# A change to a kernel

A Trainium2 kernel in raw Bass. Each change is traced through the code before it is run; then its result is given, and at the end why.

## The inputs

The reference program's inputs, by name, type and shape:

~~~text
L0_attn_x: float32 [8, 256, 128]
L0_attn_Wq: float32 [128, 128]
L0_attn_Wk: float32 [128, 128]
L0_attn_Wv: float32 [128, 128]
L0_attn_Wo: float32 [128, 128]
L0_attn_lq1: float32 [8]
L0_attn_lk1: float32 [8]
L0_attn_lq2: float32 [8]
L0_attn_lk2: float32 [8]
L0_ffn_Wr: float32 [128, 8]
L0_ffn_br: float32 [8]
L0_ffn_W1: float32 [8, 128, 512]
L0_ffn_b1: float32 [8, 512]
L0_ffn_g1: float32 [8, 512]
L0_ffn_be1: float32 [8, 512]
L0_ffn_W2: float32 [8, 512, 128]
L0_ffn_b2: float32 [8, 128]
L0_ffn_g2: float32 [8, 128]
L0_ffn_be2: float32 [8, 128]
~~~

## The kernel

This version passes the check below. Parts that the changes do not touch are left out, as marked.

~~~python
from contextlib import ExitStack
import math
import concourse.bass as bass
from concourse import mybir
F32 = mybir.dt.float32
BF16 = mybir.dt.bfloat16
I32 = mybir.dt.int32
U32 = mybir.dt.uint32
ALU = mybir.AluOpType
ACT = mybir.ActivationFunctionType
X = mybir.AxisListType.X
P = 128
BATCH, SEQ, DIM = 8, 256, 128
TOK = BATCH * SEQ
TT = TOK // P
NE, TOPK, FF = 8, 2, 512
FC = FF // P
SLOT_TILES = TOPK * TOK // P + NE - 1
EPS = 1e-5
BIG = 3.0e38
HEADS, HD, SUB = 8, 8, 16
VD = DIM // HEADS
# ... lines 23 to 29 stand in the diff
    def __call__(self, ins):
        ins.then_inc(self.sem, 1)
        self.n += 1
        self.eng.wait_ge(self.sem, self.n)
class LoopSteps:
    def __init__(self, eng, sem):
        self.eng, self.sem, self.base, self.n = eng, sem, 0, 0
    def start(self, base):
        self.base, self.n = base, 0
    def __call__(self, ins):
        ins.then_inc(self.sem, 1)
        self.n += 1
        self.eng.wait_ge(self.sem, self.base + self.n)
def build(nc, x, Wq, Wk, Wv, Wo, lq1, lk1, lq2, lk2, Wr, br, W1, b1, g1, be1, W2, b2, g2, be2, out, stages=("f1", "at", "f2")):
    with ExitStack() as ctx:
        def sb(name, shape, dt=F32):
            return ctx.enter_context(nc.sbuf_tensor(name, shape, dt))
        def sem(name):
            return ctx.enter_context(nc.semaphore(name))
        bank = [ctx.enter_context(nc.psum_tensor(f"bank{i}", [P, 512], F32)) for i in range(3)]
        quad = ctx.enter_context(nc.psum_tensor("quad", [P, 4, 512], F32))
        bank += [quad[:, i, :] for i in range(4)]
        bank.append(ctx.enter_context(nc.psum_tensor("bank7", [P, 512], F32)))
        xn_dram = nc.dram_tensor("xn_scratch", [TOK, DIM], F32).ap()
        y_dram = nc.dram_tensor("y_scratch", [SLOT_TILES * P, DIM], F32).ap()
        xs = sb("xs", [P, TT, DIM])
        xn = sb("xn", [P, TT, DIM])
# ... lines 57 to 70 left out
        ident = sb("ident", [P, P])
# ... lines 72 to 74 left out
        before = sb("before", [P, P], BF16)
# ... lines 76 to 93 left out
        gate = sb("gate", [P, TOPK, TT])
# ... lines 95 to 99 left out
        tri = sb("tri", [P, NE, NE])
        rank = sb("rank", [P, TT, NE])
        posf = sb("posf", [P, TOPK * TT])
        posi = sb("posi", [P, TOPK * TT], I32)
# ... lines 104 to 110 stand in the diff
        slot_t = sb("slot_t", [P, 40])
        slot_u = sb("slot_u", [P, 40], U32)
        ecmp = sb("ecmp", [1, 40, NE])
        eidf = sb("eidf", [1, 40])
# ... lines 115 to 124 left out
        st2 = sb("st2", [P, 2, 6])
        mv2 = sb("mv2", [P, 2, 2])
        sd2 = sb("sd2", [P, 2, 1])
# ... lines 128 to 134 stand in the diff
        s_ld_w1 = sem("s_ld_w1")
        s_bc = sem("s_bc")
        s_ld_a = sem("s_ld_a")
# ... lines 138 to 151 left out
        ident16 = sb("ident16", [P, P], BF16)
        mask_q = sb("mask_q", [P, P], BF16)
        mask_k = sb("mask_k", [P, P], BF16)
        neg_half = sb("neg_half", [P, 32])
        wrow = sb("wrow", [P, 4, DIM])
        wqkvo = sb("wqkvo", [P, 4, DIM])
# ... lines 158 to 161 left out
        neg_lam = sb("neg_lam", [P, 1])
        ast = sb("ast", [P, 2, 6])
        amv = sb("amv", [P, 2, 2])
        ave = sb("ave", [P, 2])
        ars = sb("ars", [P, 2])
        axn = sb("axn", [P, 2, DIM])
        axT = sb("axT", [P, 2 * P])
        qk = sb("qk", [P, 2, 2, DIM])
        part = sb("part", [P, 3, 2, 2 * DIM], BF16)
        q6 = sb("q6", [P, 2 * SUB, SLOTS, HD], BF16)
        k6 = sb("k6", [P, 2 * SUB, SLOTS, HD], BF16)
        vaug = sb("vaug", [P, 2, HEADS, VD + 1])
        kT = sb("kT", [P, HEADS, 2 * P], BF16)
        qT = sb("qT", [P, HEADS, 2 * P], BF16)
        qmT = sb("qmT", [P, HEADS, 2 * P], BF16)
        mx = sb("mx", [P, 2 * SUB])
        mpart = sb("mpart", [P, 3, 2 * SUB], BF16)
        prob = sb("prob", [P, 2, 2, 3 * P])
        rsum = sb("rsum", [P, 2, SUB])
        ow = sb("ow", [P, 2, SUB, VD])
        od = sb("od", [P, 2, HEADS, VD])
# ... lines 183 to 195 stand in the diff
        def moe_sync(sp, S, last):
            sp.wait_ge(S["xn"], TT)
            sp.dma_start(xn_dram.rearrange("(t p) d -> p t d", p=P), xn[:]).then_inc(S["xnst"], 16)
            def store(n, i, u):
                sp.wait_ge(S["yf"], n + 1)
                sp.dma_start(y_dram[bass.ds(n * P, P), :], yo[:, u, :]).then_inc(S[f"yst{u}"], 16)
            with sp.Fori(0, (SLOT_TILES - 1) // 2) as i:
# ... lines 203 to 210 left out
        def moe_gpsimd(pool, S):
            pool.wait_ge(S["xnst"], 16)
            pool.wait_ge(S["slot"], 1)
            def gather(n, i, u):
                pool.indirect_dma_start(out=xg[:, u, :], out_offset=None, in_=xn_dram,
                                        in_offset=bass.IndirectOffsetOnAxis(ap=slot_u[:, n:n + 1] if isinstance(n, int) else slot_u[:, bass.ds(n, 1)], axis=0)
                                        ).then_inc(S[f"xg{u}"], 16)
            def finish(n, i, u):
                e = pool.value_load(eid[0:1, bass.ds(n, 1)], min_val=0, max_val=NE - 1)
                pool.wait_ge(S["yn"], n + 1)
                if not (isinstance(n, int) and n < 2):
                    pool.wait_ge(S[f"yst{u}"], i * 16)
                pool.tensor_tensor(yo[:, u, :], yn[:, u, :], g2b[:, bass.ds(e * DIM, DIM)], ALU.mult).then_inc(S["lpool"], 1)
                pool.wait_ge(S["lpool"], n + 1)
                pool.tensor_tensor(yo[:, u, :], yo[:, u, :], be2b[:, bass.ds(e * DIM, DIM)], ALU.add).then_inc(S["yf"], 1)
            pool.wait_ge(S["eid"], 1)
            for n in range(4):
                gather(n, 0, n)
            for n in range(SLOT_TILES):
                if n + 4 < SLOT_TILES:
                    pool.wait_ge(S["xTp"], n + 1)
                    gather(n + 4, 0, n % 4)
# ... lines 233 to 248 stand in the diff
            for g in range(4):
                act.wait_ge(S["xnTp"], g + 1)
                if g:
                    act.wait_ge(S["lgp"], g)
                act.copy(xnT[:], bank[g % 2][:].rearrange("p (a b) -> p a b", a=4)).then_inc(S["xnTc"], 1)
            act.wait_ge(S["top"], 1)
            act.activation(gden[:], mw[:], ACT.Exp).then_inc(S["gexp"], 1)
            def copy_xT(m, u):
                act.wait_ge(S["xTp"], m + 1)
                if not (isinstance(m, int) and m < 2):
                    act.wait_ge(S["h"], m - 1)
                act.copy(xT[:, u, :], bank[0][:, 0:P]).then_inc(S["xTc"], 1)
            def relu(m, u):
                act.wait_ge(S["h"], m + 1)
                if not (isinstance(m, int) and m < 2):
                    act.wait_ge(S["hTp"], m - 1)
                    act.wait_ge(S["bn"], m - 1)
                act.activation(hh[:, u, :], bank[1 + u][:], ACT.Relu).then_inc(S["relu"], 1)
# ... lines 267 to 272 left out
            def body(n, u, do_x=True, do_h=True, lag=True):
                act.wait_ge(S["hTp"], n + 1)
                if not (isinstance(n, int) and n < 2):
                    act.wait_ge(S["A"], n - 1)
# ... lines 277 to 286 stand in the diff
            relu(0, 0)
            sqrt1(0, 0)
            body(0, 0, lag=False)
            body(1, 1)
            with act.Fori(1, (SLOT_TILES - 3) // 2) as i:
                for u in range(2):
                    body(i * 2 + u, u)
            for n in range(SLOT_TILES - 3, SLOT_TILES):
                body(n, n % 2, do_x=n + 2 < SLOT_TILES, do_h=n + 1 < SLOT_TILES)
            sqrt2(SLOT_TILES - 1, (SLOT_TILES - 1) % 2)
        def moe_tensor(pe, S, first):
            pe.wait_ge(s_const, NCONST)
            for g in range(4):
# ... lines 300 to 302 left out
                for j in range(4):
                    last = pe.transpose(bank[g % 2][:, j * P:(j + 1) * P], xn[:, 4 * g + j, :], ident[:])
                last.then_inc(S["xnTp"], 1)
                pe.wait_ge(S["xnTc"], g + 1)
                for j in range(4):
                    t = 4 * g + j
                    last = pe.matmul(bank[2][:, t * NE:(t + 1) * NE], xnT[:, j, :], wrs[:], start=True, stop=True)
# ... lines 310 to 318 left out
            for t in range(TT):
                last = pe.matmul(bank[4][:, 0:NE], ones16[:], picked[:, t, :], start=(t == 0), stop=(t == TT - 1))
            last.then_inc(S["rankp"], 1)
            for c in range(TOPK * TT):
                if c % 8 == 0:
                    pe.wait_ge(S["oh"], c // 8 + 1)
                last = pe.matmul(bank[5][:, 0:80], oh_lo[:, c, :], oh_hi[:, c, :, :], start=(c == 0), stop=(c == TOPK * TT - 1))
# ... lines 326 to 380 left out
        def moe_vector(dve, S, step, first):
# ... lines 382 to 397 left out
            for k in range(TOPK):
                src = lg if k == 0 else lg2
# ... lines 400 to 407 left out
            dve.tensor_tensor(mw[:], m12[:, 1, :], m12[:, 0, :], ALU.subtract).then_inc(S["top"], 1)
# ... lines 409 to 412 left out
            step(dve.tensor_tensor(tri[:], e_lt[:], ntile[:, None, :].to_broadcast([P, NE, NE]), ALU.mult))
            step(dve.tensor_reduce(start[:], tri[:], X, ALU.add))
            step(dve.tensor_tensor(end[:], start[:], ntile[:], ALU.add))
            step(dve.scalar_tensor_tensor(rank[:], start[:, None, :].to_broadcast([P, TT, NE]), float(P),
                                          bank[3][:, 0:TT * NE].rearrange("p (a b) -> p a b", b=NE), ALU.mult, ALU.add))
            for k in range(TOPK):
# ... lines 419 to 425 stand in the diff
            for q in range(4):
                c = slice(8 * q, 8 * q + 8)
                step(dve.tensor_tensor(oh_lo[:, c, :], lo_f[:, c, None].to_broadcast([P, 8, P]),
                                       lo_iota[:, None, :].to_broadcast([P, 8, P]), ALU.is_equal))
                step(dve.tensor_tensor(oh_hi[:, c, 1, :], hi_f[:, c, None].to_broadcast([P, 8, 40]),
                                       tile_iota[:, None, :].to_broadcast([P, 8, 40]), ALU.is_equal))
                step(dve.tensor_tensor(oh_hi[:, c, 0, :], oh_hi[:, c, 1, :],
                                       tcol[:, c, None].to_broadcast([P, 8, 40]), ALU.mult))
                dve.tensor_scalar(oh_hi[:, c, 1, :], oh_hi[:, c, 1, :], row_id[:], None, ALU.mult).then_inc(S["oh"], 1)
# ... lines 435 to 444 left out
            dve.tensor_tensor(gate[:, 1, :], gate[:, 0, :], gden[:], ALU.mult).then_inc(S["gate"], 1)
            if first:
                weights_vector(dve, step)
            ls = LoopSteps(dve, S["lstep"])
            PER = 4
# ... lines 450 to 497 left out
            with dve.Fori(2, (SLOT_TILES - 1) // 2) as i:
                for u in range(2):
                    body(i * 2 + u, u)
# ... lines 501 to 646 stand in the diff
            dve.wait_ge(A["lame"], 1)
# ... lines 648 to 718 stand in the diff
            step(dve.tensor_tensor(b1lo[:], b1s[:], b1hi[:, 0, :], ALU.subtract))
            step(dve.tensor_copy(b1hi[:, 1, :], b1lo[:]))
            step(dve.tensor_tensor(b1lo[:], b1lo[:], b1hi[:, 1, :], ALU.subtract))
# ... lines 722 to 728 left out
            for h in range(2):
                dve.wait_ge(s_mean, h + 1)
                for a in range(4):
                    e = 4 * h + a
                    ins = dve.tensor_tensor(w2cv[:, e], w2cv[:, e],
# ... lines 734 to 737 left out
        def weights_tensor(pe):
            pe.wait_ge(s_colc, 1)
            pe.wait_ge(s_ld_w2, 16)
            for h in range(2):
                for a in range(4):
# ... lines 743 to 747 left out
                    last = pe.matmul(o, ones[0:1, :], b2row[:, e * DIM:(e + 1) * DIM], start=False, stop=True)
            last.then_inc(s_b2m, 1)
            w2cv = w2c[:].rearrange("p (a c d) -> p a c d", a=NE, c=FC)
            for h in range(2):
                pe.wait_ge(s_w2g, h + 1)
                for c in range(FC):
                    last = pe.matmul(bank[1 + h][:].rearrange("p (a d) -> p a d", d=DIM), mean_w[:],
# ... lines 755 to 757 left out
        hold = sb("hold", [1, 2])
        gpad = sb("gpad", [1, 2])
# ... lines 760 to 779 left out
        def _(pool):
            st = Steps(pool, s_pool)
# ... lines 782 to 793 left out
            pool.iota(first_w[:], pattern=[[-1, NE]], base=NE, **io).then_inc(s_const, 1)
            pool.iota(lo_iota[:], pattern=[[1, P]], base=0, **io).then_inc(s_const, 1)
            pool.iota(tile_iota[:], pattern=[[1, 40]], base=0, **io).then_inc(s_const, 1)
            pool.iota(tcol[:], pattern=[[0, TOPK], [1, TT]], base=0, **io).then_inc(s_const, 1)
            pool.iota(row_id[:], pattern=[[0, 1]], base=0, channel_multiplier=1, allow_small_or_imprecise_dtypes=True).then_inc(s_const, 1)
            pool.wait_ge(s_const, 10)
            st(pool.tensor_copy(ident16[:], ident[:]))
            st(pool.memset(mask_q[:], 0.0))
            pool.affine_select(out=mask_k[:], in_=mask_q[:], compare_op=ALU.is_ge, fill=-BIG, base=0,
                               pattern=[[1, P]], channel_multiplier=-1).then_inc(s_const, 1)
# ... lines 804 to 809 stand in the diff
            pool.memset(k6[:, :, MAXSLOT, 0:3], 1.0).then_inc(s_const, 1)
            pool.memset(vaug[:, :, :, VD:VD + 1], 1.0).then_inc(s_const, 1)
            pool.wait_ge(s_const, 15)
            pool.dma_start(brb[:], br.rearrange("(o a) -> o a", o=1).to_broadcast([P, NE])).then_inc(s_bc, 16)
            pool.dma_start(g2b[:], g2.rearrange("(o a) d -> o (a d)", o=1).to_broadcast([P, NE * DIM])).then_inc(s_bc, 16)
            pool.dma_start(be2b[:], be2.rearrange("(o a) d -> o (a d)", o=1).to_broadcast([P, NE * DIM])).then_inc(s_bc, 16)
# ... lines 816 to 819 left out
            for h in range(2):
                pool.tensor_tensor(w2c[:].rearrange("p (a d) -> p a d", d=DIM)[:, 16 * h:16 * h + 16, :],
                                  w2s[:, 4 * h:4 * h + 4].rearrange("p a c d -> p (a c) d"),
                                  cols[:, 16 * h:16 * h + 16, None].to_broadcast([P, 16, DIM]), ALU.mult).then_inc(s_w2g, 1)
            for j, w in enumerate((lq1, lk1, lq2, lk2)):
# ... lines 825 to 832 stand in the diff
            for k in stages:
                att_scalar(act) if k == "at" else moe_scalar(act, sems[k])
        @block.tensor
        def _(pe):
            pe.wait_ge(s_ld_w, 16 * 6)
            pe.wait_ge(s_const, NCONST)
            pe.transpose(bank[6][:, 0:96], rows[:], ident[0:96, 0:96]).then_inc(s_cols, 1)
            for n, k in enumerate(stages):
                att_tensor(pe) if k == "at" else moe_tensor(pe, sems[k], n == 0)
        @block.vector
        def _(dve):
# ... lines 844 to 851 stand in the diff
STAGES = ("f1", "at", "f2")
def kernel(**inputs):
    import numpy as _np
# ... lines 855 to 867 left out
~~~

## The check

Each version is built for the chip and then run in the instruction-level simulator with its race detector on. The run must end, and the outputs must be finite and agree with the reference within bounds. A version can fail by a data race, a semaphore race, a deadlock, NaN or inf, wrong values, a read of memory that it has not written, or a refusal by the build. The simulator fills memory that was never written with NaN and refuses most reads of bytes that still belong to an earlier tile.

## Change 1, to the kernel above

~~~diff
--- before.py
+++ after.py
@@ -23,7 +23,7 @@
 SLOTS, MAXSLOT = 8, 6
 LAMBDA_INIT = 0.8 - 0.6 * math.exp(-0.3 * 6)
 GUARD = 2.0 ** 60
-ATT_STEPS = 26
+FRONT_STEPS, BACK_STEPS = 16, 7
 class Steps:
     def __init__(self, eng, sem):
         self.eng, self.sem, self.n = eng, sem, 0
@@ -104,7 +104,7 @@
         hi_i = sb("hi_i", [P, TOPK * TT], I32)
         hi_f = sb("hi_f", [P, TOPK * TT])
         lo_f = sb("lo_f", [P, TOPK * TT])
-        posu = sb("posu", [P, TOPK * TT], U32)
+        posu = sb("posu", [P, TOPK, TT + 2], U32)
         oh_lo = sb("oh_lo", [P, TOPK * TT, P], BF16)
         oh_hi = sb("oh_hi", [P, TOPK * TT, 2, 40], BF16)
         tcol = sb("tcol", [P, TOPK * TT])
@@ -128,7 +128,8 @@
         r2 = sb("r2", [P, 2, 1])
         yn = sb("yn", [P, 2, DIM])
         yo = sb("yo", [P, 2, DIM])
-        yg = sb("yg", [P, 4, TOPK, DIM])
+        yg = sb("yg", [P, 2, TOPK, DIM])
+        idx = sb("idx", [P, TOPK, 2], U32)
         s_ld_x = sem("s_ld_x")
         s_ld_w = sem("s_ld_w")
         s_ld_w2 = sem("s_ld_w2")
@@ -183,13 +184,14 @@
         osq = sb("osq", [P, 2, HEADS, VD])
         oms = sb("oms", [P, 2 * HEADS])
         orr = sb("orr", [P, 2 * HEADS])
+        vnew = sb("vnew", [P, 2, DIM])
         oT = sb("oT", [P, 2 * P])
         a_names = ("wT wTc lam lame laml var rs xn xTp xTc proj qkv clamp part kcopy qcopy kTp kTc qTp qTc s smax mparts "
-                   "qmTp qmTc st prob o on msq rms onorm oTp oTc res step").split()
+                   "qmTp qmTc st prob o on msq rms onorm oTp oTc res fstep bstep vc vaug x2").split()
         A = {n: sem(f"at_{n}") for n in a_names} if "at" in stages else {}
         names = ("x_ready mv sd rstd xn xnst xnTp xnTc lgp lg top gexp gate picked rankp pos oh slotp slot eid "
                  "xg0 xg1 xg2 xg3 xTp xTc h relu bn mv1 sq1 hTp hTa hTb A ya mv2 sq2 yn yf yst0 yst1 "
-                 "yg0 yg1 yg2 yg3 comb lstep lpool").split()
+                 "yg0 yg1 idx comb lstep lpool").split()
         sems = {k: {n: sem(f"{k}_{n}") for n in names} for k in stages if k != "at"}
         block = ctx.enter_context(nc.Block())
         NCONST = 16
@@ -233,16 +235,18 @@
                 if n:
                     finish(n - 1, (n - 1) // 2, (n - 1) % 2)
             finish(SLOT_TILES - 1, (SLOT_TILES - 1) // 2, 0)
+        def combine_gpsimd(pool, S):
             pool.wait_ge(S["yst0"], 16 * ((SLOT_TILES + 1) // 2))
             pool.wait_ge(S["yst1"], 16 * (SLOT_TILES // 2))
-            for t in range(TT):
-                if t >= 4:
-                    pool.wait_ge(S["comb"], t - 3)
-                for k in range(TOPK):
-                    c = k * TT + t
-                    pool.indirect_dma_start(out=yg[:, t % 4, k, :], out_offset=None, in_=y_dram,
-                                            in_offset=bass.IndirectOffsetOnAxis(ap=posu[:, c:c + 1], axis=0)
-                                            ).then_inc(S[f"yg{t % 4}"], 16)
+            def turn(b, waited=False):
+                if not waited:
+                    pool.wait_ge(S["idx"], b + 1)
+                for u in range(2):
+                    for k in range(TOPK):
+                        pool.indirect_dma_start(out=yg[:, u, k, :], out_offset=None, in_=y_dram,
+                                                in_offset=bass.IndirectOffsetOnAxis(ap=idx[:, k, u:u + 1], axis=0)
+                                                ).then_inc(S[f"yg{u}"], 16)
+            return turn
         def moe_scalar(act, S):
             act.wait_ge(S["mv"], TT)
             act.activation(sdev[:], mv[:, :, 1], ACT.Sqrt, bias=eps_c[:]).then_inc(S["sd"], 1)
@@ -277,10 +281,11 @@
                 act.copy(hT[:, u, 0:256], bank[3][:, 0:256]).then_inc(S["hTa"], 1)
                 if do_x:
                     copy_xT(n + 2, u)
+                if do_h:
+                    relu(n + 1, 1 - u)
                 if lag:
                     sqrt2(n - 1, 1 - u)
                 if do_h:
-                    relu(n + 1, 1 - u)
                     sqrt1(n + 1, 1 - u)
             copy_xT(0, 0)
             copy_xT(1, 1)
@@ -419,7 +424,7 @@
                 step(dve.tensor_tensor(eq[:], oh[:, k], rank[:], ALU.mult))
                 step(dve.tensor_reduce(posf[:, k * TT:(k + 1) * TT], eq[:], X, ALU.add))
             step(dve.tensor_copy(posi[:], posf[:]))
-            dve.tensor_copy(posu[:], posf[:]).then_inc(S["pos"], 1)
+            dve.tensor_copy(posu[:, :, 0:TT], posf[:].rearrange("p (k t) -> p k t", k=TOPK)).then_inc(S["pos"], 1)
             step(dve.tensor_scalar(hi_i[:], posi[:], 7, None, ALU.arith_shift_right))
             step(dve.tensor_copy(hi_f[:], hi_i[:]))
             step(dve.scalar_tensor_tensor(lo_f[:], hi_f[:], -float(P), posf[:], ALU.mult, ALU.add))
@@ -501,146 +506,182 @@
             body(SLOT_TILES - 1, 0, do_h=False)
             y_part(SLOT_TILES - 1, 0)
             y_norm(SLOT_TILES - 1, 0)
-            base = TT + PER * SLOT_TILES
-            for t in range(TT):
-                dve.wait_ge(S[f"yg{t % 4}"], 32 * (t // 4 + 1))
-                dve.scalar_tensor_tensor(xs[:, t, :], yg[:, t % 4, 0, :], gate[:, 0, t:t + 1], xs[:, t, :],
-                                         ALU.mult, ALU.add).then_inc(S["lstep"], 1)
-                dve.wait_ge(S["lstep"], base + t + 1)
-                dve.scalar_tensor_tensor(xs[:, t, :], yg[:, t % 4, 1, :], gate[:, 1, t:t + 1], xs[:, t, :],
-                                         ALU.mult, ALU.add).then_inc(S["comb"], 1)
-        def att_gpsimd(pool):
-            with pool.Fori(0, BATCH) as b:
-                pool.wait_ge(A["var"], b + 1)
-                pool.tensor_tensor(ars[:], ave[:], neg_half[:, 0:2], ALU.pow).then_inc(A["rs"], 1)
-                pool.wait_ge(A["part"], b + 1)
-                pool.tensor_tensor(gpad[:, 1:2], neg_half[0:1, 0:1], neg_half[0:1, 0:1], ALU.mult)
-                for j, at in ((0, slice(0, 4, 3)), (0, slice(5, 6)), (1, slice(1, 5, 3)), (2, slice(2, 3))):
-                    n = len(range(*at.indices(8)))
-                    last = pool.tensor_copy(k6[:, :, at, :], part[:, j, 1, :].rearrange("p (a e) -> p a e", e=HD)[:, :, None, :]
-                                            .to_broadcast([P, 2 * SUB, n, HD]))
-                last.then_inc(A["kcopy"], 1)
-                pool.wait_ge(A["msq"], b + 1)
-                pool.tensor_tensor(orr[:], oms[:], neg_half[:, 0:2 * HEADS], ALU.pow).then_inc(A["rms"], 1)
+        def combine_vector(dve, S, base):
+            def next_index(b):
+                dve.tensor_copy(idx[:], posu[:, :, bass.ds(b * 2, 2)]).then_inc(S["idx"], 1)
+            def turn(b):
+                for k in range(TOPK):
+                    for u in range(2):
+                        if k == 0:
+                            dve.wait_ge(S[f"yg{u}"], b * 32 + 32)
+                        else:
+                            dve.wait_ge(S["lstep"], b * 2 + (base + u + 1))
+                        ins = dve.scalar_tensor_tensor(
+                            xs[:, bass.ds(b * 2 + u, 1), :].rearrange("p a e -> p (a e)"), yg[:, u, k, :],
+                            gate[:, k:k + 1, bass.ds(b * 2 + u, 1)].rearrange("p a e -> p (a e)"),
+                            xs[:, bass.ds(b * 2 + u, 1), :].rearrange("p a e -> p (a e)"), ALU.mult, ALU.add)
+                        ins.then_inc(S["lstep" if k == 0 else "comb"], 1)
+                dve.wait_ge(S["comb"], b * 2 + 2)
+            return next_index, turn
+        def turns(eng, turn):
+            turn(0, True, False)
+            with eng.Fori(1, BATCH) as t:
+                turn(t, True, True)
+            turn(BATCH, False, True)
+        def att_gpsimd(pool, gather):
+            def turn(t, front, back):
+                if front:
+                    pool.wait_ge(A["var"], t + 1)
+                    pool.tensor_tensor(ars[:], ave[:], neg_half[:, 0:2], ALU.pow).then_inc(A["rs"], 1)
+                    gather(t + 1, waited=True)
+                if back:
+                    pool.wait_ge(A["msq"], t)
+                    pool.tensor_tensor(orr[:], oms[:], neg_half[:, 0:2 * HEADS], ALU.pow).then_inc(A["rms"], 1)
+            gather(0)
+            turns(pool, turn)
         def att_scalar(act):
             act.wait_ge(A["wT"], 1)
             act.copy(wqkvo[:].rearrange("p a b -> p (a b)"), bank[7][:]).then_inc(A["wTc"], 1)
             act.wait_ge(A["lam"], 1)
             act.activation(lam_e[:], lam_s[:], ACT.Exp).then_inc(A["lame"], 1)
-            with act.Fori(0, BATCH) as b:
-                act.wait_ge(A["xTp"], b + 1)
-                act.copy(axT[:], bank[0][:, 0:2 * P]).then_inc(A["xTc"], 1)
-                for u in range(2):
-                    act.wait_ge(A["proj"], b * 2 + u + 1)
-                    act.activation(qk[:, 0, u, :], bank[1][:, 0:DIM], ACT.Copy, scale=HD ** -0.5)
-                    act.copy(qk[:, 1, u, :], bank[1][:, DIM:2 * DIM])
-                    act.copy(vaug[:, u, :, 0:VD], bank[1][:, 2 * DIM:3 * DIM].rearrange("p (a e) -> p a e", e=VD)).then_inc(A["qkv"], 1)
-                for u in range(2):
-                    act.wait_ge(A["kTp"], b * 2 + u + 1)
-                    act.copy(kT[:, :, u * P:u * P + P], bank[2][:].bitcast(BF16).rearrange("p (a e) -> p a e", e=P)).then_inc(A["kTc"], 1)
-                for u in range(2):
-                    act.wait_ge(A["qmTp"], b * 2 + u + 1)
-                    act.copy(qmT[:, :, u * P:u * P + P], bank[2][:].bitcast(BF16).rearrange("p (a e) -> p a e", e=P)).then_inc(A["qmTc"], 1)
+            def turn(t, front, back):
+                c = t - 1
+                if back:
+                    for u, bk in enumerate((2, 0)):
+                        act.wait_ge(A["qmTp"], c * 2 + u + 1)
+                        act.copy(qmT[:, :, u * P:u * P + P], bank[bk][:].bitcast(BF16).rearrange("p (a e) -> p a e", e=P)).then_inc(A["qmTc"], 1)
                 for g in range(HEADS):
-                    act.wait_ge(A["st"], b * 8 + g + 1)
-                    if g >= 2:
-                        act.wait_ge(A["o"], b * 8 + g - 1)
-                    act.activation(prob[:, g % 2], quad[:, g % 2 * 2:g % 2 * 2 + 2, 0:3 * P], ACT.Exp).then_inc(A["prob"], 1)
-                act.wait_ge(A["oTp"], b + 1)
-                act.copy(oT[:], bank[1][:, 0:2 * P]).then_inc(A["oTc"], 1)
+                    if back:
+                        act.wait_ge(A["st"], c * 8 + g + 1)
+                        if g >= 2:
+                            act.wait_ge(A["o"], c * 8 + g - 1)
+                        act.activation(prob[:, g % 2], quad[:, g % 2 * 2:g % 2 * 2 + 2, 0:3 * P], ACT.Exp).then_inc(A["prob"], 1)
+                    if front and g == 1:
+                        act.wait_ge(A["xTp"], t + 1)
+                        act.copy(axT[:], bank[1][:, 0:2 * P]).then_inc(A["xTc"], 1)
+                    if front and g in (3, 4):
+                        u = g - 3
+                        act.wait_ge(A["proj"], t * 2 + u + 1)
+                        act.activation(qk[:, 0, u, :], bank[1][:, 0:DIM], ACT.Copy, scale=HD ** -0.5)
+                        act.copy(qk[:, 1, u, :], bank[1][:, DIM:2 * DIM]).then_inc(A["qkv"], 1)
+                        if u == 0:
+                            act.copy(vnew[:, 0, :], bank[1][:, 2 * DIM:3 * DIM]).then_inc(A["vc"], 1)
+                        else:
+                            act.copy(vnew[:, 1, :], bank[1][:, 2 * DIM:3 * DIM]).then_inc(A["vc"], 1)
+                if front:
+                    for u in range(2):
+                        act.wait_ge(A["kTp"], t * 2 + u + 1)
+                        act.copy(kT[:, :, u * P:u * P + P], quad[:, u, :].bitcast(BF16).rearrange("p (a e) -> p a e", e=P)).then_inc(A["kTc"], 1)
+                    for u in range(2):
+                        act.wait_ge(A["qTp"], t * 2 + u + 1)
+                        act.copy(qT[:, :, u * P:u * P + P], quad[:, 2 + u, :].bitcast(BF16).rearrange("p (a e) -> p a e", e=P)).then_inc(A["qTc"], 1)
+                if back:
+                    act.wait_ge(A["oTp"], c + 1)
+                    act.copy(oT[:], bank[1][:, 0:2 * P]).then_inc(A["oTc"], 1)
+            turns(act, turn)
         def att_tensor(pe):
             pe.wait_ge(s_ld_a, 80)
             for j in range(4):
                 last = pe.transpose(bank[7][:, j * P:(j + 1) * P], wrow[:, j, :], ident[:])
             last.then_inc(A["wT"], 1)
-            def turn8(src, u):
+            pe.wait_ge(A["wTc"], 1)
+            def turn8(src, u, dst):
                 for hp in range(HEADS):
-                    last = pe.transpose(bank[2 + 0 if src is not q6 else 2][:].bitcast(BF16)[:, hp * P:hp * P + P],
+                    last = pe.transpose(dst.bitcast(BF16)[:, hp * P:hp * P + P],
                                         src[:, u * SUB + 2 * hp:u * SUB + 2 * hp + 2].rearrange("p a s e -> p (a s e)"), ident16[:])
                 return last
-            with pe.Fori(0, BATCH) as b:
-                pe.wait_ge(A["xn"], b + 1)
-                for u in range(2):
-                    last = pe.transpose(bank[0][:, u * P:u * P + P], axn[:, u, :], ident[:])
-                last.then_inc(A["xTp"], 1)
-                pe.wait_ge(A["xTc"], b + 1)
-                for u in range(2):
+            def scores(b, n):
+                u, h0, per = (0, 8 * n, 4) if n < 2 else (1, 4 * (n - 2), 2)
+                w = (u + 1) * P
+                if n >= 2:
+                    pe.wait_ge(A["smax"], b * 6 + n - 1)
+                for a in range(per):
+                    hs = [(h, slice(64 * (h % 2), 64 * (h % 2) + MAXSLOT * HD), quad[:, n % 2 * 2 + h % 2, a * w:(a + 1) * w])
+                          for h in (h0 + 2 * a, h0 + 2 * a + 1)]
                     if u:
-                        pe.wait_ge(A["qkv"], b * 2 + 1)
-                    pe.matmul(bank[1][:, 0:3 * DIM], axT[:, u * P:u * P + P], wqkvo[:, 0:3, :], start=True, stop=True).then_inc(A["proj"], 1)
-                pe.wait_ge(A["kcopy"], b + 1)
-                for u in range(2):
-                    if u:
-                        pe.wait_ge(A["kTc"], b * 2 + 1)
-                    turn8(k6, u).then_inc(A["kTp"], 1)
-                pe.wait_ge(A["kTc"], b * 2 + 2)
-                pe.wait_ge(A["qcopy"], b + 1)
-                for u in range(2):
-                    if u:
-                        pe.wait_ge(A["qTc"], b * 2 + 1)
-                    turn8(q6, u).then_inc(A["qTp"], 1)
-                pe.wait_ge(A["qTc"], b * 2 + 2)
-                for n in range(6):
-                    u, h0, per = (0, 8 * n, 4) if n < 2 else (1, 4 * (n - 2), 2)
-                    w = (u + 1) * P
-                    if n >= 2:
-                        pe.wait_ge(A["smax"], b * 6 + n - 1)
-                    for a in range(per):
-                        hs = [(h, slice(64 * (h % 2), 64 * (h % 2) + MAXSLOT * HD), quad[:, n % 2 * 2 + h % 2, a * w:(a + 1) * w])
-                              for h in (h0 + 2 * a, h0 + 2 * a + 1)]
-                        if u:
-                            for h, r, o in hs:
-                                pe.matmul(o[:, 0:P], qT[r, h // 2, P:2 * P], kT[r, h // 2, 0:P], start=True, stop=True)
                         for h, r, o in hs:
-                            pe.matmul(o[:, w - P:w], ident16[:], mask_q[:], start=True, stop=False)
-                        for h, r, o in hs:
-                            last = pe.matmul(o[:, w - P:w], qT[r, h // 2, u * P:u * P + P], kT[r, h // 2, u * P:u * P + P],
-                                             start=False, stop=True)
-                    last.then_inc(A["s"], 1)
-                pe.wait_ge(A["mparts"], b + 1)
-                for u in range(2):
-                    if u:
-                        pe.wait_ge(A["qmTc"], b * 2 + 1)
-                    turn8(q6, u).then_inc(A["qmTp"], 1)
-                pe.wait_ge(A["qmTc"], b * 2 + 2)
-                def scores_t(g):
-                    if g >= 2:
-                        pe.wait_ge(A["prob"], b * 8 + g - 1)
-                    hs = [(slice(64 * p, 64 * p + 64), quad[:, g % 2 * 2 + p, :]) for p in range(2)]
-                    for r, o in hs:
-                        pe.matmul(o[:, P:2 * P], kT[r, g, 0:P], qmT[r, g, P:2 * P], start=True, stop=True)
-                    for r, o in hs:
-                        pe.matmul(o.rearrange("p (a e) -> p a e", e=2 * P)[:, :, 0:P], ident16[:],
-                                  mask_k[:, None, :].to_broadcast([P, 2, P]), start=True, stop=False)
-                    for r, o in hs:
-                        pe.matmul(o[:, 0:P], kT[r, g, 0:P], qmT[r, g, 0:P], start=False, stop=False)
-                    for r, o in hs:
-                        last = pe.matmul(o[:, 2 * P:3 * P], kT[r, g, P:2 * P], qmT[r, g, P:2 * P], start=False, stop=True)
-                    last.then_inc(A["st"], 1)
-                def values(g):
-                    pe.wait_ge(A["prob"], b * 8 + g + 1)
-                    v0, v1 = (vaug[:, u, g, :] for u in range(2))
-                    for p in range(2):
-                        c = slice((2 * g + p) * (VD + 1), (2 * g + p + 1) * (VD + 1))
-                        pr = prob[:, g % 2, p, :]
-                        pe.matmul(bank[7][:, c], pr[:, 0:P], v0, start=True, stop=True)
-                        pe.matmul(bank[0][:, c], pr[:, P:2 * P], v0, start=True, stop=False)
-                        last = pe.matmul(bank[0][:, c], pr[:, 2 * P:3 * P], v1, start=False, stop=True)
-                    last.then_inc(A["o"], 1)
+                            pe.matmul(o[:, 0:P], qT[r, h // 2, P:2 * P], kT[r, h // 2, 0:P], start=True, stop=True)
+                    for h, r, o in hs:
+                        pe.matmul(o[:, w - P:w], ident16[:], mask_q[:], start=True, stop=False)
+                    for h, r, o in hs:
+                        last = pe.matmul(o[:, w - P:w], qT[r, h // 2, u * P:u * P + P], kT[r, h // 2, u * P:u * P + P],
+                                         start=False, stop=True)
+                last.then_inc(A["s"], 1)
+            def scores_t(b, g):
+                if g >= 2:
+                    pe.wait_ge(A["prob"], b * 8 + g - 1)
+                hs = [(slice(64 * p, 64 * p + 64), quad[:, g % 2 * 2 + p, :]) for p in range(2)]
+                for r, o in hs:
+                    pe.matmul(o[:, P:2 * P], kT[r, g, 0:P], qmT[r, g, P:2 * P], start=True, stop=True)
+                for r, o in hs:
+                    pe.matmul(o.rearrange("p (a e) -> p a e", e=2 * P)[:, :, 0:P], ident16[:],
+                              mask_k[:, None, :].to_broadcast([P, 2, P]), start=True, stop=False)
+                for r, o in hs:
+                    pe.matmul(o[:, 0:P], kT[r, g, 0:P], qmT[r, g, 0:P], start=False, stop=False)
+                for r, o in hs:
+                    last = pe.matmul(o[:, 2 * P:3 * P], kT[r, g, P:2 * P], qmT[r, g, P:2 * P], start=False, stop=True)
+                last.then_inc(A["st"], 1)
+            def values(b, g):
+                pe.wait_ge(A["prob"], b * 8 + g + 1)
+                v0, v1 = (vaug[:, u, g, :] for u in range(2))
+                for p in range(2):
+                    c = slice((2 * g + p) * (VD + 1), (2 * g + p + 1) * (VD + 1))
+                    pr = prob[:, g % 2, p, :]
+                    pe.matmul(bank[7][:, c], pr[:, 0:P], v0, start=True, stop=True)
+                    pe.matmul(bank[0][:, c], pr[:, P:2 * P], v0, start=True, stop=False)
+                    last = pe.matmul(bank[0][:, c], pr[:, 2 * P:3 * P], v1, start=False, stop=True)
+                last.then_inc(A["o"], 1)
+            def turn(t, front, back):
+                c = t - 1
+                if back:
+                    pe.wait_ge(A["mparts"], c + 1)
+                    turn8(q6, 0, bank[2][:]).then_inc(A["qmTp"], 1)
+                    turn8(q6, 1, bank[0][:]).then_inc(A["qmTp"], 1)
+                    pe.wait_ge(A["qmTc"], c * 2 + 2)
+                    pe.wait_ge(A["vaug"], c + 1)
                 for g in range(HEADS + 1):
-                    if g < HEADS:
-                        scores_t(g)
-                    if g:
-                        values(g - 1)
-                pe.wait_ge(A["onorm"], b + 1)
-                for u in range(2):
-                    last = pe.transpose(bank[1][:, u * P:u * P + P], od[:, u].rearrange("p a e -> p (a e)"), ident[:])
-                last.then_inc(A["oTp"], 1)
-                pe.wait_ge(A["oTc"], b + 1)
-                for u in range(2):
-                    last = pe.matmul(bank[1][:, (2 + u) * P:(3 + u) * P], oT[:, u * P:u * P + P], wqkvo[:, 3, :], start=True, stop=True)
-                last.then_inc(A["res"], 1)
-        def att_vector(dve, step):
+                    if back and g < HEADS:
+                        scores_t(c, g)
+                    if back and g:
+                        values(c, g - 1)
+                    if front and g == 0:
+                        pe.wait_ge(A["xn"], t + 1)
+                        for u in range(2):
+                            last = pe.transpose(bank[1][:, u * P:u * P + P], axn[:, u, :], ident[:])
+                        last.then_inc(A["xTp"], 1)
+                    if front and g in (2, 3):
+                        u = g - 2
+                        if u == 0:
+                            pe.wait_ge(A["xTc"], t + 1)
+                        else:
+                            pe.wait_ge(A["vc"], t * 2 + 1)
+                        pe.matmul(bank[1][:, 0:3 * DIM], axT[:, u * P:u * P + P], wqkvo[:, 0:3, :], start=True, stop=True).then_inc(A["proj"], 1)
+                if front:
+                    pe.wait_ge(A["kcopy"], t + 1)
+                    for u in range(2):
+                        turn8(k6, u, quad[:, u, :]).then_inc(A["kTp"], 1)
+                    for u in range(2):
+                        turn8(q6, u, quad[:, 2 + u, :]).then_inc(A["qTp"], 1)
+                    pe.wait_ge(A["qTc"], t * 2 + 2)
+                    for n in range(3):
+                        scores(t, n)
+                if back:
+                    pe.wait_ge(A["onorm"], c + 1)
+                    for u in range(2):
+                        last = pe.transpose(bank[1][:, u * P:u * P + P], od[:, u].rearrange("p a e -> p (a e)"), ident[:])
+                    last.then_inc(A["oTp"], 1)
+                if front:
+                    scores(t, 3)
+                    scores(t, 4)
+                if back:
+                    pe.wait_ge(A["oTc"], c + 1)
+                    for u in range(2):
+                        last = pe.matmul(bank[1][:, (2 + u) * P:(3 + u) * P], oT[:, u * P:u * P + P], wqkvo[:, 3, :], start=True, stop=True)
+                    last.then_inc(A["res"], 1)
+                if front:
+                    scores(t, 5)
+            turns(pe, turn)
+        def att_vector(dve, step, next_index, combine):
             dve.wait_ge(s_ld_a, 80)
             step(dve.tensor_tensor(lam_p[:], lam_in[:, 0:4:2, :], lam_in[:, 1:4:2, :], ALU.mult))
             dve.tensor_reduce(lam_s[:], lam_p[:], X, ALU.add).then_inc(A["lam"], 1)
@@ -648,71 +689,111 @@
             step(dve.tensor_tensor(neg_lam[:], lam_e[:, 1:2], lam_e[:, 0:1], ALU.subtract))
             step(dve.tensor_scalar(neg_lam[:], neg_lam[:], -LAMBDA_INIT, None, ALU.add))
             dve.wait_ge(A["wTc"], 1)
-            ls = LoopSteps(dve, A["step"])
-            with dve.Fori(0, BATCH) as b:
-                ls.start(b * ATT_STEPS)
+            fs, bs = LoopSteps(dve, A["fstep"]), LoopSteps(dve, A["bstep"])
+            def norm(b):
                 for u in range(2):
-                    ls(dve.bn_stats(ast[:, u, :], xs[:, bass.ds(b * 2 + u, 1), :]))
-                    dve.memset(hold[:, u:u + 1], 0.0)
-                    dve.bn_aggr(amv[:, u, :], ast[:, u, :]).then_inc(A["step"], 1)
-                    ls.n += 1
-                dve.wait_ge(A["step"], ls.base + ls.n)
+                    dve.bn_stats(ast[:, u, :], xs[:, bass.ds(b * 2 + u, 1), :]).then_inc(A["fstep"], 1)
+                    fs.n += 1
+                dve.wait_ge(A["fstep"], fs.base + fs.n)
+                dve.memset(hold[:, 0:1], 0.0)
+                for u in range(2):
+                    dve.bn_aggr(amv[:, u, :], ast[:, u, :]).then_inc(A["fstep"], 1)
+                    fs.n += 1
+                dve.wait_ge(A["fstep"], fs.base + fs.n)
                 dve.tensor_scalar(ave[:], amv[:, :, 1], EPS, None, ALU.add).then_inc(A["var"], 1)
                 dve.wait_ge(A["rs"], b + 1)
                 for u in range(2):
                     last = dve.tensor_scalar(axn[:, u, :], xs[:, bass.ds(b * 2 + u, 1), :].rearrange("p a e -> p (a e)"),
                                              amv[:, u, 0:1], ars[:, u:u + 1], ALU.subtract, ALU.mult)
                 last.then_inc(A["xn"], 1)
+            def split(b, back):
                 dve.wait_ge(A["qkv"], b * 2 + 2)
                 qk2 = qk[:].rearrange("p a u e -> p a (u e)")
-                ls(dve.tensor_scalar(qk2, qk2, GUARD, -GUARD, ALU.min, ALU.max))
-                ls(dve.tensor_copy(part[:, 0], qk2))
-                ls(dve.tensor_tensor(qk2, qk2, part[:, 0], ALU.subtract))
-                ls(dve.tensor_copy(part[:, 1], qk2))
-                ls(dve.tensor_tensor(qk2, qk2, part[:, 1], ALU.subtract))
-                dve.tensor_copy(part[:, 2], qk2).then_inc(A["part"], 1)
-                dve.wait_ge(A["part"], b + 1)
-                for j, lo, n in ((0, 0, 3), (1, 3, 2), (2, 5, 1)):
-                    last = dve.tensor_copy(q6[:, :, lo:lo + n, :], part[:, j, 0, :].rearrange("p (a e) -> p a e", e=HD)[:, :, None, :]
+                fs(dve.tensor_scalar(qk2, qk2, GUARD, -GUARD, ALU.min, ALU.max))
+                for j in range(3):
+                    fs(dve.tensor_copy(part[:, j], qk2))
+                    if j < 2:
+                        fs(dve.tensor_tensor(qk2, qk2, part[:, j], ALU.subtract))
+                for dst, a, j, at in ((k6, 1, 0, slice(0, 4, 3)), (k6, 1, 0, slice(5, 6)), (k6, 1, 1, slice(1, 5, 3)), (k6, 1, 2, slice(2, 3)),
+                                      (q6, 0, 0, slice(0, 3)), (q6, 0, 1, slice(3, 5)), (q6, 0, 2, slice(5, 6))):
+                    n = len(range(*at.indices(SLOTS)))
+                    last = dve.tensor_copy(dst[:, :, at, :], part[:, j, a, :].rearrange("p (a e) -> p a e", e=HD)[:, :, None, :]
                                            .to_broadcast([P, 2 * SUB, n, HD]))
-                last.then_inc(A["qcopy"], 1)
+                last.then_inc(A["kcopy"], 1)
+            def row_max(b, n):
+                u, h0, per = (0, 8 * n, 4) if n < 2 else (1, 4 * (n - 2), 2)
+                dve.wait_ge(A["s"], b * 6 + n + 1)
+                c = u * SUB + h0
+                dve.tensor_reduce(mx[:, c:c + 2 * per].rearrange("p (a q) -> p q a", q=2),
+                                  quad[:, n % 2 * 2:n % 2 * 2 + 2, :].rearrange("p q (a e) -> p q a e", a=per), X, ALU.max
+                                  ).then_inc(A["smax"], 1)
+            def max_parts(b):
+                dve.wait_ge(A["smax"], b * 6 + 6)
+                fs(dve.tensor_scalar(mx[:], mx[:], -1.0, None, ALU.mult))
+                for j in range(3):
+                    fs(dve.tensor_copy(mpart[:, j, :], mx[:]))
+                    if j < 2:
+                        fs(dve.tensor_tensor(mx[:], mx[:], mpart[:, j, :], ALU.subtract))
+                dve.tensor_copy(q6[:, :, MAXSLOT, 0:3], mpart[:].rearrange("p j a -> p a j")).then_inc(A["mparts"], 1)
+            def outputs(c):
+                dve.wait_ge(A["o"], c * 8 + 8)
+                obs = [bank[7 if u == 0 else 0][:, 0:SUB * (VD + 1)].rearrange("p (a e) -> p a e", e=VD + 1) for u in range(2)]
                 for u in range(2):
-                    dve.wait_ge(A["qTp"], b * 2 + u + 1)
-                    dve.tensor_copy(qT[:, :, u * P:u * P + P], bank[2][:].bitcast(BF16).rearrange("p (a e) -> p a e", e=P)).then_inc(A["qTc"], 1)
-                for n in range(6):
-                    u, h0, per = (0, 8 * n, 4) if n < 2 else (1, 4 * (n - 2), 2)
-                    dve.wait_ge(A["s"], b * 6 + n + 1)
-                    c = u * SUB + h0
-                    dve.tensor_reduce(mx[:, c:c + 2 * per].rearrange("p (a q) -> p q a", q=2),
-                                      quad[:, n % 2 * 2:n % 2 * 2 + 2, :].rearrange("p q (a e) -> p q a e", a=per), X, ALU.max
-                                      ).then_inc(A["smax"], 1)
-                dve.wait_ge(A["smax"], b * 6 + 6)
-                ls(dve.tensor_scalar(mx[:], mx[:], -1.0, None, ALU.mult))
-                for j in range(3):
-                    ls(dve.tensor_copy(mpart[:, j, :], mx[:]))
-                    if j < 2:
-                        ls(dve.tensor_tensor(mx[:], mx[:], mpart[:, j, :], ALU.subtract))
-                dve.tensor_copy(q6[:, :, MAXSLOT, 0:3], mpart[:].rearrange("p j a -> p a j")).then_inc(A["mparts"], 1)
-                dve.wait_ge(A["o"], b * 8 + 8)
+                    last = dve.reciprocal(rsum[:, u, :], obs[u][:, :, VD])
+                bs(last)
+                bs(dve.tensor_scalar(rsum[:, :, 1:SUB:2], rsum[:, :, 1:SUB:2], neg_lam[:], None, ALU.mult))
                 for u in range(2):
-                    ob = bank[7 if u == 0 else 0][:, 0:SUB * (VD + 1)].rearrange("p (a e) -> p a e", e=VD + 1)
-                    ls(dve.reciprocal(rsum[:, u, :], ob[:, :, VD]))
-                    ls(dve.tensor_scalar(rsum[:, u, 1:SUB:2], rsum[:, u, 1:SUB:2], neg_lam[:], None, ALU.mult))
-                    ls(dve.tensor_tensor(ow[:, u], ob[:, :, 0:VD], rsum[:, u, :, None].to_broadcast([P, SUB, VD]), ALU.mult))
+                    last = dve.tensor_tensor(ow[:, u], obs[u][:, :, 0:VD], rsum[:, u, :, None].to_broadcast([P, SUB, VD]), ALU.mult)
+                bs(last)
                 owv = ow[:].rearrange("p u a e -> p (u a) e")
-                odv = od[:].rearrange("p u a e -> p (u a) e")
-                ls(dve.tensor_tensor(odv, owv[:, 0:2 * SUB:2, :], owv[:, 1:2 * SUB:2, :], ALU.add))
-                osv = osq[:].rearrange("p u a e -> p (u a) e")
-                ls(dve.tensor_tensor(osv, odv, odv, ALU.mult))
-                ls(dve.tensor_reduce(oms[:], osv, X, ALU.add))
+                bs(dve.tensor_tensor(odv, owv[:, 0:2 * SUB:2, :], owv[:, 1:2 * SUB:2, :], ALU.add))
+                bs(dve.tensor_tensor(osv, odv, odv, ALU.mult))
+                bs(dve.tensor_reduce(oms[:], osv, X, ALU.add))
                 dve.tensor_scalar(oms[:], oms[:], 1.0 / VD, EPS, ALU.mult, ALU.add).then_inc(A["msq"], 1)
-                dve.wait_ge(A["rms"], b + 1)
-                ls(dve.tensor_scalar(orr[:], orr[:], 1.0 - LAMBDA_INIT, None, ALU.mult))
+            odv = od[:].rearrange("p u a e -> p (u a) e")
+            osv = osq[:].rearrange("p u a e -> p (u a) e")
+            def rms(c):
+                dve.wait_ge(A["rms"], c + 1)
+                bs(dve.tensor_scalar(orr[:], orr[:], 1.0 - LAMBDA_INIT, None, ALU.mult))
                 dve.tensor_tensor(odv, odv, orr[:, :, None].to_broadcast([P, 2 * HEADS, VD]), ALU.mult).then_inc(A["onorm"], 1)
-                dve.wait_ge(A["res"], b + 1)
-                ls(dve.tensor_tensor(xs[:, bass.ds(b * 2, 2), :], xs[:, bass.ds(b * 2, 2), :],
-                                     bank[1][:, 2 * P:4 * P].rearrange("p (a e) -> p a e", e=DIM), ALU.add))
-                assert ls.n == ATT_STEPS, ls.n
+            def residual(c):
+                dve.wait_ge(A["res"], c + 1)
+                x2 = xs[:, bass.ds(c * 2, 2), :]
+                dve.tensor_tensor(x2, x2, bank[1][:, 2 * P:4 * P].rearrange("p (a e) -> p a e", e=DIM), ALU.add).then_inc(A["x2"], 1)
+            def turn(t, front, back):
+                c = t - 1
+                fs.start(t * FRONT_STEPS)
+                bs.start(c * BACK_STEPS)
+                if front:
+                    combine(t)
+                    next_index(t + 1)
+                    norm(t)
+                    split(t, back)
+                if back:
+                    outputs(c)
+                if front:
+                    dve.wait_ge(A["vc"], t * 2 + 2)
+                    dve.tensor_copy(vaug[:, :, :, 0:VD], vnew[:].rearrange("p u (a e) -> p u a e", e=VD)).then_inc(A["vaug"], 1)
+                    row_max(t, 0)
+                    row_max(t, 1)
+                if back:
+                    rms(c)
+                if front:
+                    row_max(t, 2)
+                    row_max(t, 3)
+                    row_max(t, 4)
+                if back:
+                    residual(c)
+                if front:
+                    row_max(t, 5)
+                    max_parts(t)
+                    assert fs.n == FRONT_STEPS, fs.n
+                if back:
+                    assert bs.n == BACK_STEPS, bs.n
+            next_index(0)
+            turns(dve, turn)
+            for u in range(2):
+                dve.wait_ge(sems["f1"][f"yg{u}"], 32 * (BATCH + 1))
         def weights_vector(dve, step):
             dve.wait_ge(s_ld_w, 16 * 6)
             step(dve.tensor_copy(b1hi[:, 0, :], b1s[:]))
@@ -804,6 +885,7 @@
             pool.wait_ge(s_const, 11)
             pool.affine_select(out=mask_q[:], in_=mask_q[:], compare_op=ALU.is_ge, fill=-BIG, base=0,
                                pattern=[[-1, P]], channel_multiplier=1).then_inc(s_const, 1)
+            st(pool.memset(posu[:], 0))
             pool.memset(neg_half[:], -0.5).then_inc(s_const, 1)
             st(pool.memset(q6[:].bitcast(F32), 0.0))
             st(pool.memset(k6[:].bitcast(F32), 0.0))
@@ -825,8 +907,12 @@
                 pool.dma_start(lam_in[:, j, :], w.rearrange("(o a) -> o a", o=1).to_broadcast([P, HD])).then_inc(s_lam, 16)
             pool.wait_ge(s_lam, 64)
             pool.memset(gpad[:, 0:1], 0.0).then_inc(s_ld_a, 16)
-            for k in stages:
-                att_gpsimd(pool) if k == "at" else moe_gpsimd(pool, sems[k])
+            moe_gpsimd(pool, sems["f1"])
+            att_gpsimd(pool, combine_gpsimd(pool, sems["f1"]))
+            moe_gpsimd(pool, sems["f2"])
+            gather = combine_gpsimd(pool, sems["f2"])
+            for b in range(BATCH):
+                gather(b)
         @block.scalar
         def _(act):
             act.wait_ge(s_const, NCONST)
@@ -844,8 +930,14 @@
             step = Steps(dve, s_dve)
             dve.wait_ge(s_cols, 1)
             dve.tensor_copy(cols[:], bank[6][:, 0:96]).then_inc(s_colc, 1)
-            for n, k in enumerate(stages):
-                att_vector(dve, step) if k == "at" else moe_vector(dve, sems[k], step, n == 0)
+            base = TT + 4 * SLOT_TILES
+            moe_vector(dve, sems["f1"], step, True)
+            att_vector(dve, step, *combine_vector(dve, sems["f1"], base))
+            moe_vector(dve, sems["f2"], step, False)
+            next_index, combine = combine_vector(dve, sems["f2"], base)
+            for b in range(BATCH):
+                next_index(b)
+                combine(b)
 _INS = ['L0_attn_x', 'L0_attn_Wq', 'L0_attn_Wk', 'L0_attn_Wv', 'L0_attn_Wo', 'L0_attn_lq1', 'L0_attn_lk1',
         'L0_attn_lq2', 'L0_attn_lk2', 'L0_ffn_Wr', 'L0_ffn_br', 'L0_ffn_W1', 'L0_ffn_b1', 'L0_ffn_g1',
         'L0_ffn_be1', 'L0_ffn_W2', 'L0_ffn_b2', 'L0_ffn_g2', 'L0_ffn_be2']
~~~

### Trace

1. Hunks in order.
- Constants: `ATT_STEPS` becomes `FRONT_STEPS, BACK_STEPS = 16, 7`.
- `posu` becomes [P, 2, 18]; `yg` goes from 4 to 2 slots; `idx` [P, 2, 2] and `vnew` [P, 2, 128] are new.
- Semaphores: `step` becomes `fstep`/`bstep`; `vc`, `vaug`, `x2`, `idx` are new; `yg2`, `yg3` go.
- GpSimd: the y gather moves into `combine_gpsimd`, two tiles per turn.
- Scalar MoE: `relu(n + 1)` moves ahead of `sqrt2(n - 1)`.
- Vector: `posu` is written through a strided view; combine becomes `combine_vector`.
- Attention: all four engines are pipelined as front of batch t with back of batch c = t - 1, over banks 0, 1, 2, 7 and `quad`.
- Setup: `posu` memset; stage calls are written out.

2. Step counts. `norm` gives 2 + 2 = 4, `split` 1 + 3 + 2 = 6, `max_parts` 1 + 3 + 2 = 6: 16. `outputs` gives 6 and `rms` 1: 7. Both asserts hold. Bases `t * 16` and `c * 7` match what earlier turns incremented, since turn 0 has only a front and turn 8 only a back.

3. Index bounds and initialisation. `next_index(8)` reads `posu[:, :, 16:18]`, the padding. `st(pool.memset(posu[:], 0))` completes before later `s_const` increments; the Vector engine starts after `s_cols`, whose transpose follows `NCONST`. The padding is 0, so gather 8 reads y row 0, already stored. This closes.

4. Does a gather read `idx` before it is written? Gather 0 waits `S["idx"]` at 1. Gather t + 1 has `waited=True` but follows `pool.wait_ge(A["var"], t + 1)`. On the Vector queue `next_index(t + 1)` precedes `norm(t)`, whose waits on `fstep` precede the `var` increment. The Trainium skill's PSUM page states that this queue is strict FIFO, and those later completed instructions cover the copy. It holds.

5. Is `idx` or `yg` overwritten too soon? `combine(t)` waits both `yg{u}` at 32t + 32, so gather t has finished with `idx`; it then waits `comb` at 2t + 2 before `next_index(t + 1)`. Trip t = 3: 128 and 8. The next gather cannot start before that. In f2, `gather(b)` waits `idx` at b + 1, with the same order. Only one turn is in flight per `yg` semaphore, so 32 means both DMAs landed.

6. Gather 8 is never consumed. Could f2 overwrite `y_dram` beneath it? The Vector engine waits `yg{u}` at 32 * 9 = 288 before f2, and the f2 stores need `yf`, behind `yn` from that engine. Closed.

7. Combine arithmetic. `base = TT + 4 * SLOT_TILES` equals the old base; for tile 2b + u the second term waits base + 2b + u + 1. Each tile increments `comb` once, in tile order, as before. `gate[:, k:k+1, ds]` reduces to [P, 1]; a run-time offset on that scalar is new, and nothing printed refuses it.

8. PE start of a turn with t = 3, c = 2. It waits `mparts` 3, then writes bank 2 and bank 0. Bank 0's last reader is `outputs(1)`, earlier on the Vector queue than `mparts` 3. `qmTc` 6 precedes `values`, which reuse bank 0. Then `vaug` 3 is waited. `vaug` for batch 3 is written only after `outputs(2)` waited `o` 24, so the values matmuls have finished reading it.

9. Bank 1. The transpose at g = 0 waits `xn` 4, later on the Vector queue than `residual(1)`, which read columns 256 to 511. Projection 0 waits `xTc` 4; projection 1 waits `vc` 7, incremented by the last of Scalar's three reads. The `od` transpose is behind `qTc` 8, after Scalar's second `vc` copy. The residual matmul waits `oTc` 3. No two engines meet in this bank.

10. Can PE and Scalar lock up in the interleaving? At g = 3, Scalar writes prob 3, then waits projection 0, which PE issued at g = 2 after prob 1. PE at g = 3 waits `vc`, supplied next. Scalar's prob 4 needs `st` for g = 4, issued after projection 1, which only needs that `vc`. No cycle.

11. `quad`. Front transposes follow `values(c, 7)`, which waited the last `prob`, and `kcopy`. They use four banks, two copied to `kT`, two to `qT`; PE waits `qTc` 2t + 2, and Scalar's FIFO covers the `kT` copies. Scores 2 waits smax 1 and scores 5 waits smax 4. Vector performs row maxima 0, 1, then `rms`, 2, 3, 4, `residual`, 5; PE's `onorm` wait after scores 2 is met after maximum 1. `mparts` covers all six before `scores_t` reuses the banks.

12. `q6` and `k6`. `split(t)` writes after `qkv` 2t + 2, behind the projections, themselves behind the `qmT` transposes of c. During `qT(t)` the max slot of `q6` is old, but scores use only 48 of each 64 rows. `vnew` is rewritten after projection t, behind `xn` t + 1, after the previous `vaug` copy.

13. GpSimd waits `var` t + 1, gathers, then waits `msq` t; Vector needs `rs` before the back and `rms` afterwards. The order agrees. Turn 8 waits `msq` 8 only.

14. The moved `relu(n + 1)` waits `h` n + 2, `hTp` n and `bn` n. `body(n)` already waited `hTp` n + 1, and none of these names is a result of `sqrt2(n - 1)`. Whether PE's `h` depends on it stands in left-out lines; the printed waits show no cycle.

15. `residual` increments `x2`, and nothing waits on it; the old code waited after this add. For c = 0 to 6 later Vector waits cover it. For c = 7, f2 starts after only the `yg` waits. The write covers tiles 14 and 15. The Trainium skill's VectorE page warns that a same-engine read-after-write is not safe by the drain alone. Is there a wait before f2 reads tile 14? Those opening lines are left out. `TT` lstep increments precede the slot tiles, which fits a statistics step per tile, and a completed later step would cover the FIFO-earlier residual; where the waits sit is not shown. This stays possible, not established.

16. Space barely moves: `yg` shrinks by 2048 bytes per partition and `vnew` adds 1024. Semaphores grow by two net, and the listed names total 136 beside the others.

17. Forecast: the pipelined ordering closes. The riskiest new access is `y_dram` beneath gather 8, closed by `dve.wait_ge(sems["f1"][f"yg{u}"], 32 * (BATCH + 1))`. The leftover risk is a data race on `xs` tiles 14 and 15 entering f2, followed by the moved `relu`. A pass is the likelier result.

Verdict before the run: it passes the check (chance of passing: 70 in 100).

### Result

The version failed with a data race.

~~~text
RaceCondition: Single-core race (core 0)
READ(xs) without proper synchronization with prior op WRITE(xs) which is DVE instruction #1008, but this READ is only synchronized with DVE instructions through #1007.
Prior Instruction I-6247 : DVE TensorTensor wait:S[at_res]>=8 out=[dt.float32@xs_set+1792:[[2048, 128], [1, 256]]] in=[dt.float32@xs_set+1792:[[2048, 128], [1, 256]], dt.float32@bank1_set+256:[[512, 128], [1, 256]]] op=AluOpType.add  update:S[at_x2]++1
Current Instruction I-6264 : DVE BNStats out=[dt.float32@stats_set+84:[[96, 128], [1, 6]]] in=[dt.float32@xs_set+1792:[[2048, 128], [1, 128]]]  update:S[f2_lstep]++1
~~~

## Trying a fix

Step 15 found this fault. I-6247, DVE #1008, is `residual(7)` (`at_res` 8); I-6264 is f2's first statistics read of tile 14 (1792 = 14 * 128), synchronized only through #1007. A wait for `x2` at `BATCH` supplies the missing order.

~~~diff
--- before.py
+++ after.py
@@ -793,4 +793,5 @@
             next_index(0)
             turns(dve, turn)
+            dve.wait_ge(A["x2"], BATCH)
             for u in range(2):
                 dve.wait_ge(sems["f1"][f"yg{u}"], 32 * (BATCH + 1))
~~~

Turns 1 to 8 each increment `x2` once, so the count reaches 8 and the wait ends. It covers all eight residual adds before f2 reads `xs`. No space or semaphore is added, and a deadlock is excluded because nothing before the add depends on the wait. The remaining risk is a second fault later in f2 that this race hid, such as in the unrolled combine; the f1 stage has already run much of the same code. Chance of passing: 88 in 100.

The patched version passed the check.

The run confirms that the missing wait was the only fault this check found; the patched version was not run on a chip. The patch cures the fault. It holds the Vector engine's start of f2 until the last add has completed, and leaves the pipelining as it is. A wait for `c + 1` at the end of `residual(c)`, as the old `ls` gave, would also order this read, but would add that wait to every turn; it was not run.

## Why change 1 failed

The rule behind the message: on the Vector engine a same-engine read needs a wait that covers the write, for instance on its own completion or on that of a later compute instruction of the same queue, or an explicit drain; here the read was covered only through #1007. Before the change `ls(...)` waited after this add.

Harm on a chip is unclear: the Trainium skill's VectorE page measures stale reads between consecutive instructions and says that one intervening op removed them. Offset 84 = 14 × 6 makes earlier tiles' statistics likely to intervene.

The trace in hindsight. Step 15 reached the exact place, then allowed for waits among the f2 statistics that it said were not shown, arguing that "a completed later step would cover" the add, and called the race possible only. Step 17 let that outweigh the evidence, said that "the pipelined ordering closes", which is false at this exit, and forecast a pass.

The printed code pointed the other way. `x2` is new, so no unchanged line can wait on it, and the only waits added at the exit of `att_vector` are on `yg`. The `TT` increments of `lstep` show counts, not waits. The message, which came after the forecast, shows the BNStats with no wait of its own. A dropped completion wait with no printed replacement should have ranked above an unseen one.

Step 14's worry over the moved `relu` did not come true in simulation: the patched version keeps that order.

To carry over. When a loop is pipelined and a completion wait becomes a bare increment, find the wait that covers each such write, on its own semaphore or on a later instruction of the same queue, and test the final trip, where the next batch's front no longer supplies the wait before the following stage reads the data.
